# A change to a kernel

A Trainium2 kernel in raw Bass. Each change is traced through the code before it is run; then its result is given, and at the end why.

## The inputs

From the reference program:

~~~python
kernel_name = 'mk_macaron_d2_jaxref_r8_58c84e'
~~~

The reference program's inputs, by name, type and shape:

~~~text
L0_attn_x: float32 [32, 256, 128]
L0_attn_W_qkv: float32 [384, 128]
L0_attn_b_qkv: float32 [384]
L0_ffn_router_w: float32 [128, 8]
L0_ffn_w1: float32 [8, 128, 512]
L0_ffn_b1: float32 [8, 512]
L0_ffn_w2: float32 [8, 512, 128]
L0_ffn_b2: float32 [8, 128]
L0_ffn_gamma: float32 [8, 128]
L0_ffn_beta: float32 [8, 128]
L1_attn_w_q: float32 [128, 1024]
L1_attn_w_k: float32 [128, 1024]
L1_attn_w_v: float32 [128, 1024]
L1_attn_w_o: float32 [1024, 128]
L1_attn_rel_bias_table: float32 [32, 16]
L1_ffn_w_gate: float32 [352, 128]
L1_ffn_w_up: float32 [352, 128]
L1_ffn_w_down: float32 [128, 352]
~~~

## The kernel

This version passes the check below. Parts that the changes do not touch are left out, as marked.

~~~python
from contextlib import ExitStack
import math
import numpy as np
import concourse.bass as bass
import concourse.mybir as mybir
F32 = mybir.dt.float32
F16 = mybir.dt.float16
I32 = mybir.dt.int32
U32 = mybir.dt.uint32
ALU = mybir.AluOpType
ACT = mybir.ActivationFunctionType
AX = mybir.AxisListType
P = 128
D = 128
SEQ = 256
# ... lines 16 to 19 left out
GROUPS = TILES // GT
GN = GT * P
SEQ_TILES = SEQ // P
GROUP_SEQS = GN // SEQ
# ... lines 24 to 42 left out
    def sb(self, name, shape, dtype=F32):
        return self.stack.enter_context(self.nc.sbuf_tensor(self.prefix + name, shape, dtype))
    def ps(self, name, shape, dtype=F32):
        return self.stack.enter_context(self.nc.psum_tensor(self.prefix + name, shape, dtype))
    def sem(self, name):
        self.sems.append(self.stack.enter_context(self.nc.semaphore(self.prefix + name)))
        return self.sems[-1]
class Chain:
    def __init__(self, eng, sem):
        self.eng, self.sem, self.n = eng, sem, 0
# ... lines 53 to 72 left out
        self.rows, self.eps = rows, eps
# ... lines 74 to 80 left out
        for part in range(first_part, self.PARTS):
# ... lines 82 to 123 left out
        zT = m.sb("zT", [P, GN])
        qT = m.sb("qT", [P, GN])
        kT = m.sb("kT", [P, GN])
        val = m.sb("val", [P, GT, D])
# ... lines 128 to 137 left out
        o_ps = m.ps("o_ps", [P, GT, D])
# ... lines 139 to 143 left out
        q_done, k_done, v_done = m.sem("q_done"), m.sem("k_done"), m.sem("v_done")
# ... lines 145 to 284 left out
TOP_K = 2
# ... lines 286 to 291 left out
STEP = 8
STEPS = TILES // STEP
SET = 2
SET_TILES = SET * BLOCK_TILES
SETS = -(-(TOKENS * TOP_K // BLOCK_ROWS + EXPERTS - 1) // (2 * SET)) * 2
# ... lines 297 to 301 left out
RING = 4
# ... lines 303 to 323 left out
def route_tokens(nc, name, x_res, ident, a, w, dram_rows, scattered, stream):
    with ExitStack() as stack:
# ... lines 326 to 332 left out
        before = m.sb("before", [P, P], F16)
        ones = m.sb("ones", [P, P], F16)
# ... lines 335 to 338 left out
        zT = m.sb("zT", [P, STEP * P])
# ... lines 340 to 351 left out
        target = [m.sb(f"target{b}", [P, STEP, TOP_K], U32) for b in range(2)]
# ... lines 353 to 378 left out
        def step_pairs(eng, pair, behind_first=None):
# ... lines 380 to 505 left out
        def _(act):
            def normalise(j, s):
# ... lines 508 to 511 left out
                for r in range(STEP):
                    ins = act.activation(z[s][:, r:r + 1, 0, 0:D], x_res[:, bass.ds(i * STEP + r, 1), :], ACT.Identity,
                                         bias=shift[:, r:r + 1], scale=ln.rstd[:, r:r + 1])
# ... lines 515 to 521 left out
            def pair(j):
# ... lines 523 to 537 left out
        def _(pe):
# ... lines 539 to 559 left out
            def pair(j):
# ... lines 561 to 569 left out
        def _(pool):
            def pair(j):
# ... lines 572 to 584 left out
def run_experts(nc, name, ident, w, dram_rows, dram_results, returned):
    with ExitStack() as stack:
        m = Memory(nc, stack, name)
        z = [m.sb(f"z{b}", [P, SET_TILES, ROW]) for b in range(RING)]
        slot = [m.sb(f"slot{b}", [P, SET_TILES], U32) for b in range(RING)]
# ... lines 590 to 597 left out
        result = [m.sb(f"result{b}", [P, SET_TILES, D]) for b in range(2)]
# ... lines 599 to 601 left out
        o_ps = [m.ps(f"o_ps{b}", [P, SET_TILES, D]) for b in range(2)]
# ... lines 603 to 621 left out
        def early(n, first):
            return isinstance(n, int) and n < first
# ... lines 624 to 674 left out
        def _(pe):
# ... lines 676 to 709 left out
            pair = experts(mybir.EngineType.PE, 1, 2)
# ... lines 711 to 713 left out
            for n in range(SETS):
                following, pair = pair[:SET], pair[SET:]
                for b in range(SET):
# ... lines 717 to 721 left out
                    if b == 0 and not pair and n + 2 < SETS:
                        pair = experts(mybir.EngineType.PE, n + 2, min(2, SETS - n - 2))
                now = following
        @block.scalar
        def _(act):
# ... lines 727 to 731 left out
            def hidden(n, b, e):
                for half in range(HALVES):
                    act.wait_ge(h_done, (n * SET + b) * HALVES + (half + 1))
                    for c in range(half * 2, half * 2 + 2):
                        ins = act.activation(hT[:, b, c, :], h_ps[half][:, c % 2, :], ACT.Gelu, scale=1.0 / (EXPERT_Z_SCALE * W1_SCALE),
                                             bias=w["b1"][:, bass.ds(e, 1), c])
                    ins.then_inc(h_ready, 1)
            def pair(j):
# ... lines 740 to 863 left out
class Combine:
    HALVES = 2
    HALF = GT // HALVES
# ... lines 867 to 875 left out
    def load(self, sp, i, first):
        for h in range(self.HALVES):
# ... lines 878 to 883 left out
            rows = self.HALF * TOP_K
# ... lines 885 to 892 left out
    def weigh_second(self, act, i, first=0):
# ... lines 894 to 900 left out
    def add_first(self, v, i, first=0):
# ... lines 902 to 909 left out
    def add_second(self, eng, i, first=0):
# ... lines 911 to 916 left out
    def add(self, v, i, first=0):
# ... lines 918 to 937 left out
        self.scale = mem.sb(name + "_scale", [P, self.blocks])
        self.inverse = mem.sb(name + "_inverse", [P, self.blocks])
# ... lines 940 to 970 left out
class Fp4Stream:
    def __init__(self, mem, name, width, peak):
        self.width, self.blocks, self.peak = width, width // FP4_BLOCK, peak
        self.raised = mem.sb(name + "_raised", [P, self.blocks])
        self.scale = mem.sb(name + "_scale", [P, self.blocks])
        self.inverse = mem.sb(name + "_inverse", [P, self.blocks])
# ... lines 977 to 983 left out
        return v.tensor_reduce(self.peak, self.blocked(src), AX.X, ALU.max, apply_absolute_value=True)
# ... lines 985 to 990 left out
    def invert(self, v):
        return v.reciprocal(self.inverse[:], self.raised[:])
    def divide(self, eng, src, part=0, parts=1):
        at, size, blocks = self.width // parts * part, self.width // parts, self.blocks // parts
        inverse = self.inverse[:, part * blocks:(part + 1) * blocks]
        return eng.tensor_tensor(self.blocked(self.ratio[:, at:at + size]), self.blocked(src[:, at:at + size]),
                                 self.per_block(inverse, blocks), ALU.mult)
    def size(self, act, sized, part=0, parts=1):
        at, size = self.width // parts * part, self.width // parts
        return act.activation(sized, self.ratio[:, at:at + size], ACT.Abs, scale=STEP_SCALE)
    def round_up(self, v, sized, part=0, parts=1):
        at, size = self.width // parts * part, self.width // parts
        return v.scalar_tensor_tensor(self.steps[:, at:at + size], sized, ROUND, self.ratio[:, at:at + size], ALU.max, ALU.add)
    def round_back(self, v, sized, part=0, parts=1):
        at, size = self.width // parts * part, self.width // parts
        steps = self.steps[:, at:at + size]
        return v.scalar_tensor_tensor(steps, sized, ROUND, steps, ALU.max, ALU.subtract, reverse1=True)
    def rescale(self, eng, out):
        return eng.tensor_tensor(self.blocked(out), self.blocked(self.steps[:]), self.per_block(self.scale[:], self.blocks), ALU.mult)
class Fp4Weights:
# ... lines 1011 to 1013 left out
        self.w_up_gate, self.w_down, self.ident, self.a = w_up_gate, w_down, ident, a
        self.rows = m.sb("rows", [P, self.HALVES + INNER])
# ... lines 1016 to 1019 left out
    def load(self, sp):
# ... lines 1021 to 1025 left out
        sp.dma_start(self.rows[:, self.HALVES:self.HALVES + INNER], self.a["w_down"]).then_inc(self.loaded, 16)
    def zero(self, v):
        v.memset(self.rows[:], 0.0).then_inc(self.zeroed, 1)
    def quantise(self, v, chain):
# ... lines 1030 to 1033 left out
        self.quant.rescale(v, self.rows[:]).then_inc(self.quantised, 1)
# ... lines 1035 to 1045 left out
    def keep(self, act):
        act.wait_ge(self.turned, 3)
        for n in range(2):
            act.activation(self.w_up_gate[:, n * INNER:(n + 1) * INNER], self.t_ps[n][:, 0:INNER], ACT.Copy).then_inc(self.kept, 1)
        for c, (_, size) in enumerate(INNER_CHUNKS):
            act.activation(self.w_down[0:size, c, :], self.t_ps[2][0:size, c * P:(c + 1) * P], ACT.Copy).then_inc(self.kept, 1)
        act.wait_ge(self.kept, 2 + CHUNK_COUNT)
RAW_BESIDE_END = (8, 12, 28)
def fp4_ffn(nc, name, x_res, ident, w_up_gate, w_down, ln, raw_there, out_dram, attention):
    with ExitStack() as stack:
# ... lines 1056 to 1069 left out
        o_ps = m.ps("o_ps", [P, GT, D])
# ... lines 1071 to 1099 left out
        def _(v):
            chain = Chain(v, link)
            def z_scales(i):
# ... lines 1103 to 1108 left out
                quant_z.invert(v).then_inc(z_inverted, 1)
# ... lines 1110 to 1121 left out
            def h_scales(i):
# ... lines 1123 to 1125 left out
                quant_h.invert(v).then_inc(h_inverted, 1)
# ... lines 1127 to 1137 left out
            def add_output(i):
                v.wait_ge(o_done, i + 1)
                xg = x_res[:, bass.ds(i * GT, GT), :]
                v.scalar_tensor_tensor(xg, o_ps[:], 0.5, xg, ALU.mult, ALU.add).then_inc(o_free, 1)
# ... lines 1142 to 1215 left out
        def _(act):
            def normalise(i):
                if there(i, -1):
                    act.wait_ge(z_divided, i)
                for r in range(GT):
                    t = bass.ds(i * GT + r, 1)
                    ins = act.activation(z[:, r * D:(r + 1) * D], x_res[:, t, :].rearrange("p t d -> p (t d)"), ACT.Identity,
                                         bias=shift[:, t], scale=ln.rstd[:, t])
# ... lines 1224 to 1237 left out
            def z_turn(i):
# ... lines 1239 to 1241 left out
                act.activation(zqT[:], t_ps[:], ACT.Copy).then_inc(zqT_ready, 1)
# ... lines 1243 to 1247 left out
            def h_turn(i, r):
                act.wait_ge(h_turned, i * GT + (r + 1))
                act.activation(hqT[r % 2][:], t_ps[:, 0:CHUNK_COUNT * P].rearrange("p (c t) -> p c t", t=P),
                               ACT.Copy).then_inc(hqT_ready, 1)
# ... lines 1252 to 1285 left out
            last = GROUPS - 1
# ... lines 1287 to 1295 left out
        def _(pe):
# ... lines 1297 to 1341 left out
            def body(i):
                ahead, behind = there(i, 1), there(i, -1)
# ... lines 1344 to 1368 left out
            last = GROUPS - 1
# ... lines 1370 to 1374 left out
HEADS = 16
D_HEAD = 64
# ... lines 1377 to 1379 left out
QUAD = 4
QUADS = HEADS // QUAD
PROBS = 4
SCORES = 2
TURNS = 4
NEGS = 2
OUTPUTS = 2
# ... lines 1387 to 1399 stand in the diff
GROUP_PAIRS = GROUP_SEQS * HEADS // 2
DISTANCES = 2 * SEQ
class PositionBias:
    def __init__(self, nc, m, bias, a):
        self.bias, self.a = bias, a
        self.vec_dram = nc.dram_tensor("bias_by_distance", (HEADS, DISTANCES), F32, kind="Internal").ap()
# ... lines 1406 to 1418 left out
    def skew(self, sp):
        sp.wait_ge(self.written, 16)
        for t in range(SEQ_TILES):
            src = bass.AP(self.vec_dram.tensor, t * P, [[1, P], [DISTANCES, HEADS], [1, SEQ]])
            sp.dma_start(self.reversed[:, t, :, :], src).then_inc(self.skewed, 16)
# ... lines 1424 to 1426 left out
    def keep(self, act):
        act.wait_ge(self.picked, 1)
        act.activation(self.vec[:], self.vec_ps[0:HEADS, :], ACT.Copy).then_inc(self.kept, 1)
    def turn_round(self, act):
        act.wait_ge(self.skewed, 16 * SEQ_TILES)
        for t in range(SEQ_TILES):
            act.activation(self.bias[:, t, :, :], self.reversed[:, t, :, ::-1], ACT.Copy, scale=SCORE_SCALE).then_inc(self.bias_ready, 1)
        act.wait_ge(self.bias_ready, SEQ_TILES)
# ... lines 1435 to 1497 left out
class AttentionWeights:
# ... lines 1499 to 1502 left out
        self.wo = m.sb("wo", [P, HEADS // 2, D])
        self.loaded = m.sem("attention_loaded")
    def load(self, sp):
        sp.dma_start(self.w[:, Q], self.a["wq"]).then_inc(self.loaded, 16)
        sp.dma_start(self.w[:, K], self.a["wk"]).then_inc(self.loaded, 16)
        sp.dma_start(self.w[:, V], self.a["wv"]).then_inc(self.loaded, 16)
        sp.dma_start(self.wo[:], self.a["wo"]).then_inc(self.loaded, 16)
    def wait(self, eng):
        eng.wait_ge(self.loaded, self.LOADS)
def bias_attention(nc, name, x_res, ident, bias, norms, weights, raw_done):
    with ExitStack() as stack:
        m = Memory(nc, stack, name)
# ... lines 1515 to 1526 stand in the diff
        neg = [m.sb(f"neg{b}", [P, 2, SEQ_TILES, SEQ]) for b in range(NEGS)]
        neg_max = [m.sb(f"neg_max{b}", [P, 2, SEQ_TILES]) for b in range(NEGS)]
        raised = [m.sb(f"raised{b}", [P, 2, SEQ_TILES]) for b in range(NEGS)]
        prob = [m.sb(f"prob{b}", [P, 2, SEQ_TILES, SEQ]) for b in range(PROBS)]
# ... lines 1531 to 1537 stand in the diff
        s_ps = [m.ps(f"s_ps{b}", [P, SEQ_TILES, SEQ]) for b in range(2 * SCORES)]
        o_ps = [m.ps(f"o_ps{b}", [P, 2, SEQ]) for b in range(OUTPUTS)]
# ... lines 1540 to 1552 stand in the diff
        r_done, r_added = ([m.sem(f"r_{key}{b}") for b in range(GROUP_SEQS)] for key in ("done", "added"))
        carried, max_begun, taken = m.sem("carried"), m.sem("max_begun"), m.sem("taken")
        value_ready, ones_ready = m.sem("value_ready"), m.sem("ones_ready")
        block = stack.enter_context(nc.Block())
# ... lines 1557 to 1563 stand in the diff
        def early(i, p, n):
            return isinstance(i, int) and i * GROUP_PAIRS + p < n
        def pair_behind(i, p, n):
            return (i, p + n) if p + n < GROUP_PAIRS else (i + 1, p + n - GROUP_PAIRS)
        def pair_before(i, p, n):
            if p >= n:
                return (i, p - n)
            return None if first_group(i) else (i - 1, p - n + GROUP_PAIRS)
        def nth(i, p):
            return i * GROUP_PAIRS + (p + 1)
# ... lines 1574 to 1578 left out
        def turn_use(i, p):
            return i * (GROUP_PAIRS // TURNS) + (p // TURNS + 1)
        def qk_use(i, g, n):
            return i * (HEADS // 2) + (g * QUAD_PAIRS + n + 1)
        def v_use(i, g):
            return i * QUADS + (g + 1)
        def place(p):
            return p // QUAD, p % QUAD // QUAD_PAIRS, p % QUAD_PAIRS
# ... lines 1587 to 1596 stand in the diff
            def turn_high(i, p):
                sp.wait_ge(p_high[owner(p)], nth_high(i, p))
                sp.sem_inc(carried, 1)
                if not early(i, p, TURNS):
                    sp.wait_ge(o_done, nth(i, p) - TURNS)
                    sp.sem_inc(carried, 1)
                turn(p, HIGH)
            def turn_low(i, p):
                sp.wait_ge(p_low, nth(i, p))
                sp.sem_inc(carried, 1)
                turn(p, LOW)
            def turn(p, part):
                sp.dma_start_transpose(probT[p % TURNS][:, part].rearrange("p h t c q -> p (h t c) q"),
                                       parts[p % PROBS][:, part].rearrange("p h t n -> p (h t n)")).then_inc(turned[p % TURNS], 16)
            def copy_for_values(i):
                sp.wait_ge(z_low, i + 1)
                sp.sem_inc(carried, 1)
                if not first_group(i):
                    sp.wait_ge(v_done[0], v_use(i - 1, QUADS - 1))
                    sp.sem_inc(carried, 1)
                sp.dma_start(valueT[:], zT[:]).then_inc(value_ready, 16)
            def group(i, ahead):
                for p in range(GROUP_PAIRS):
                    turn_high(i, p)
                    turn_low(i, p)
                    if p == Z_PAIR and ahead:
                        copy_for_values(i + 1)
# ... lines 1624 to 1628 left out
        def _(v):
            chain = Chain(v, link)
            def biased_max(i, p):
                g, b, n = place(p)
                v.wait_ge(s_done, nth(i, p))
                if not early(i, p, NEGS):
                    v.wait_ge(exp_ready, nth(i, p) - NEGS)
                v.sem_inc(max_begun, 1)
                for h in range(2):
                    for t in range(SEQ_TILES):
                        ins = v.tensor_tensor_reduce(neg[p % NEGS][:, h, t, :], s_ps[p % SCORES * 2 + h][:, t, :], bias[:, t, g * QUAD + n * 2 + h, :],
                                                     -1.0 / SCORE_SCALE, HUGE, ALU.add, ALU.min, neg_max[p % NEGS][:, h, t:t + 1])
                ins.then_inc(max_done, 1)
            def raise_max(i, p):
                v.wait_ge(max_done, nth(i, p))
# ... lines 1644 to 1658 stand in the diff
            def normalise_output(i, p):
                g, b, n = place(p)
                v.wait_ge(wide_kept, nth(i, p))
                if (g, b, n) == (0, 1, 0) and not first_group(i):
                    v.wait_ge(r_done[1], i)
                v.sem_inc(max_begun, 1)
                v.tensor_tensor(outT[b][:, g * QUAD_PAIRS + n, :], o_ps[p % OUTPUTS][:, 0, :], inverse_wide[p % OUTPUTS][:], ALU.mult)\
                    .then_inc(o_kept, 1)
# ... lines 1667 to 1687 stand in the diff
                v.wait_ge(r_added[1], i + 1)
                v.sem_inc(max_begun, 1)
# ... lines 1690 to 1726 stand in the diff
            norms.raw(v, raw_done, TILES - raw_done, x_res)
            chain.link(v.memset(norms.tmp[:], 0.0))
            norms.statistics(v, chain, None, first_part=1)
            v.scalar_tensor_tensor(shift[:], norms.mv[:, :, 0], -1.0, norms.rstd[:], ALU.mult, ALU.mult).then_inc(stats_ready, 1)
            for of in (Q, K, V):
                v.wait_ge(w_split_high, of + 1)
# ... lines 1733 to 1758 stand in the diff
            def normalise(i):
                for r in range(GT):
# ... lines 1761 to 1776 stand in the diff
                    act.wait_ge(turned[p % TURNS], 32 * (turn_use(i, p) - 1))
                act.activation(parts[p % PROBS][:, HIGH], prob[p % PROBS][:], ACT.Copy).then_inc(p_high[BY_ACT], 1)
# ... lines 1779 to 1812 stand in the diff
            act.wait_ge(stats_ready, 1)
# ... lines 1814 to 1821 stand in the diff
        @block.gpsimd
        def _(pool):
            def high_part(i, p):
                pool.wait_ge(exp_ready, nth(i, p))
                if not early(i, p, PROBS):
# ... lines 1827 to 1833 stand in the diff
                                   parts[p % PROBS][:, HIGH].rearrange("p h t n -> p (h t n)"), ALU.subtract).then_inc(p_low, 1)
            def group(i):
                for p in range(GROUP_PAIRS):
                    if owner(p) == BY_POOL:
                        high_part(i, p)
                    low_part(i, p)
            pool.wait_ge(ones_ready, 1)
            group(0)
            loop_groups(pool, 1, GROUPS, group)
        @block.tensor
        def _(pe):
            def turn_z(i):
                pe.wait_ge(z_ready, i + 1)
                if not first_group(i):
                    pe.wait_ge(qk_low[Q], qk_use(i - 1, QUADS - 1, QUAD_PAIRS - 1))
                for r in range(GT):
                    ins = pe.transpose(first_ps[:, r * P:(r + 1) * P], z[:, r, :], ident[:])
                ins.then_inc(z_done, 1)
            def three_passes(out, lhsT, rhs):
# ... lines 1853 to 1887 stand in the diff
                    pe.wait_ge(qk_low[of], qk_use(i, g, n))
                if not early(i, p, SCORES):
                    pe.wait_ge(max_done, nth(i, p) - SCORES)
                toks = slice(b * SEQ, (b + 1) * SEQ)
                for t in range(SEQ_TILES):
                    rows = slice(b * SEQ + t * P, b * SEQ + (t + 1) * P)
# ... lines 1894 to 1899 left out
            def outputs(i, p):
                g, b, n = place(p)
                pe.wait_ge(v_low[b], v_use(i, g))
                if not early(i, p, OUTPUTS):
                    pe.wait_ge(o_kept, nth(i, p) - OUTPUTS)
                pe.wait_ge(turned[p % TURNS], 32 * turn_use(i, p))
                for c in range(SEQ_TILES):
                    for a, (v_part, p_part) in enumerate(PASSES):
                        for h in range(2):
                            cols = slice((n * 2 + h) * D_HEAD, (n * 2 + h + 1) * D_HEAD)
                            half = slice(h * D_HEAD, (h + 1) * D_HEAD)
                            pe.matmul(o_ps[p % OUTPUTS][half, 0, :].rearrange("p (t q) -> p t q", q=P), val[g % 2][:, v_part, b * SEQ_TILES + c, cols],
                                      probT[p % TURNS][:, p_part, h, :, c, :], start=c == 0 and a == 0,
                                      stop=c + 1 == SEQ_TILES and a + 1 == len(PASSES))
# ... lines 1914 to 1968 stand in the diff
            last = GROUPS - 1
# ... lines 1970 to 1977 stand in the diff
    def __init__(self, m, x_res, ident, x_dram, ident_dram):
        self.x_res, self.ident, self.x_dram, self.ident_dram = x_res, ident, x_dram, ident_dram
        self.ident_in = m.sem("ident_in")
        self.x_in = [m.sem(f"x_in{n}") for n in range(STREAM_PARTS)]
# ... lines 1982 to 1984 left out
    def load_ident(self, eng):
        eng.dma_start(self.ident[:], self.ident_dram).then_inc(self.ident_in, 16)
# ... lines 1987 to 1990 left out
def build(nc, a, out):
    x_dram = a["x"].rearrange("(t p) d -> p t d", p=P)
    out_dram = out.rearrange("(t p) d -> p t d", p=P)
    with ExitStack() as stack:
        m = Memory(nc, stack, "top_", clears=False)
        x_res = m.sb("x_res", [P, TILES, D])
        ident = m.sb("ident", [P, P])
# ... lines 1998 to 2000 left out
        bias = m.sb("bias", [P, SEQ_TILES, HEADS, SEQ])
# ... lines 2002 to 2029 left out
    half, exact = BUCKETS // 2, BUCKETS // 4
# ... lines 2031 to 2078 left out
~~~

## The check

Each version is built for the chip and then run in the instruction-level simulator with its race detector on. The run must end, and the outputs must be finite and agree with the reference within bounds. A version can fail by a data race, a semaphore race, a deadlock, NaN or inf, wrong values, a read of memory that it has not written, or a refusal by the build. The simulator fills memory that was never written with NaN and refuses most reads of bytes that still belong to an earlier tile.

## Change 1, to the kernel above

~~~diff
--- before.py
+++ after.py
@@ -1387,13 +1387,12 @@
 OUTPUT_LAG = 4
 Z_PAIR, RESULT_PAIRS = 10, (2, 6)
 OWNERS = BY_ACT, BY_POOL = range(2)
-HIGH_BY = (BY_ACT, BY_POOL)
+HIGH_BY = (BY_ACT, BY_POOL, BY_POOL, BY_POOL)
 Z_SCALE = 2.0 ** 8
 A_SCALE = 2.0 ** 4
 QK_SCALE = 2.0 ** 5
 VALUE_SCALE = 2.0 ** 4
 PROB_SCALE = 2.0 ** 11
-INVERSE_SCALE = 2.0 ** 19
 SCORE_SCALE = QK_SCALE * QK_SCALE
 QUAD_PAIRS = QUAD // 2
 Q, K, V = range(3)
@@ -1515,12 +1514,11 @@
         w, wo = weights.w, weights.wo
         w_high = m.sb("w_high", [P, 3, HEADS // 2, D], F16)
         w_low = m.sb("w_low", [P, 3, HEADS // 2, D], F16)
-        ident_half = m.sb("ident_half", [P, P], F16)
         z = m.sb("z", [P, GT, D])
         shift = m.sb("shift", [P, TILES])
         zT = m.sb("zT", [P, 2, GN], F16)
         valueT = m.sb("valueT", [P, 2, GN], F16)
-        ones = m.sb("ones", [P, 2, SEQ_TILES])
+        ones = m.sb("ones", [P, 1])
         raises = m.sb("raises", [P, 2, SEQ_TILES])
         qkT = [m.sb(f"qkT{b}", [P, 2, 2, QUAD_PAIRS, GN], F16) for b in range(2)]
         val = [m.sb(f"val{b}", [P, 2, GT, QUAD * D_HEAD], F16) for b in range(2)]
@@ -1531,7 +1529,6 @@
         total = [m.sb(f"total{b}", [P, 2, SEQ_TILES]) for b in range(PROBS)]
         inverse = [m.sb(f"inverse{b}", [P, 2, SEQ_TILES]) for b in range(PROBS)]
         inverse_wide = [m.sb(f"inverse_wide{b}", [P, SEQ]) for b in range(OUTPUTS)]
-        inverse_parts = [m.sb(f"inverse_parts{b}", [P, 2, SEQ_TILES, 2], F16) for b in range(PROBS)]
         parts = [m.sb(f"parts{b}", [P, 2, 2, SEQ_TILES, SEQ], F16) for b in range(PROBS)]
         probT = [m.sb(f"probT{b}", [P, 2, 2, SEQ_TILES, SEQ_TILES, P], F16) for b in range(TURNS)]
         outT = [m.sb(f"outT{b}", [P, HEADS // 2, SEQ]) for b in range(GROUP_SEQS)]
@@ -1540,13 +1537,13 @@
         first_ps = m.ps("first_ps", [P, 512])
         second_ps = m.ps("second_ps", [P, 512])
         link = m.sem("link")
-        w_split_high, w_split_low, ident_ready = m.sem("w_split_high"), m.sem("w_split_low"), m.sem("ident_ready")
+        w_split_high, w_split_low = m.sem("w_split_high"), m.sem("w_split_low")
         stats_ready, z_ready = m.sem("stats_ready"), m.sem("z_ready")
         z_done, z_high, z_low = m.sem("z_done"), m.sem("z_high"), m.sem("z_low")
         qk_done, qk_high, qk_low = ([m.sem(f"{of}_{key}") for of in ("q", "k")] for key in ("done", "high", "low"))
         v_done, v_high, v_low = ([m.sem(f"v{b}_{key}") for b in range(GROUP_SEQS)] for key in ("done", "high", "low"))
         s_done, max_done, max_ready, exp_ready = m.sem("s_done"), m.sem("max_done"), m.sem("max_ready"), m.sem("exp_ready")
-        inverted, inverse_high, inverse_ready = m.sem("inverted"), m.sem("inverse_high"), m.sem("inverse_ready")
+        inverse_ready = m.sem("inverse_ready")
         p_high, p_low = [m.sem(f"p_high{n}") for n in OWNERS], m.sem("p_low")
         turned = [m.sem(f"turned{b}") for b in range(TURNS)]
         o_done, wide_kept, o_kept = m.sem("o_done"), m.sem("wide_kept"), m.sem("o_kept")
@@ -1557,7 +1554,7 @@
         HIGH, LOW = range(2)
         PASSES = ((HIGH, HIGH), (HIGH, LOW), (LOW, HIGH))
         QK_RESCALE, V_RESCALE = QK_SCALE / (Z_SCALE * A_SCALE), VALUE_SCALE / (Z_SCALE * A_SCALE)
-        RESULT_RESCALE = 1.0 / (VALUE_SCALE * INVERSE_SCALE)
+        RESULT_RESCALE = 1.0 / VALUE_SCALE
         RAISE = math.log(PROB_SCALE)
         def first_group(i):
             return isinstance(i, int) and i == 0
@@ -1587,10 +1584,10 @@
         def follows(i, g):
             return (i, g + 1) if g + 1 < QUADS else (i + 1, 0)
         def projects(p, ahead):
-            return p % QUAD != QUAD_PAIRS and (p // QUAD + 1 < QUADS or ahead)
-        def slot_before(i, p, first, ahead):
+            return p // QUAD + 1 < QUADS or ahead
+        def step_before(i, p, first):
             if p > 0:
-                return (i, p - 1) if projects(p - 1, ahead) else None
+                return (i, p - 1)
             return None if first else (i - 1, GROUP_PAIRS - 1)
         @block.sync
         def _(sp):
@@ -1644,15 +1641,7 @@
                 v.scalar_tensor_tensor(raised[p % NEGS][:], neg_max[p % NEGS][:], 1.0, raises[:], ALU.mult, ALU.add).then_inc(max_ready, 1)
             def invert(i, p):
                 v.wait_ge(exp_ready, nth(i, p))
-                v.reciprocal(inverse[p % PROBS][:], total[p % PROBS][:]).then_inc(inverted, 1)
-            def keep_inverse_high(i, p):
-                v.wait_ge(inverted, nth(i, p))
-                v.scalar_tensor_tensor(inverse_parts[p % PROBS][:, HIGH], inverse[p % PROBS][:].rearrange("p h t -> p t h"), INVERSE_SCALE,
-                                       ones[:], ALU.mult, ALU.mult).then_inc(inverse_high, 1)
-            def keep_inverse_low(i, p):
-                v.wait_ge(inverse_high, nth(i, p))
-                v.scalar_tensor_tensor(inverse_parts[p % PROBS][:, LOW], inverse[p % PROBS][:].rearrange("p h t -> p t h"), INVERSE_SCALE,
-                                       inverse_parts[p % PROBS][:, HIGH], ALU.mult, ALU.subtract).then_inc(inverse_ready, 1)
+                v.reciprocal(inverse[p % PROBS][:], total[p % PROBS][:]).then_inc(inverse_ready, 1)
             def keep_wide(i, p):
                 v.wait_ge(o_done, nth(i, p))
                 v.tensor_scalar(inverse_wide[p % OUTPUTS][:], o_ps[p % OUTPUTS][:, 1, :], 1.0, None, ALU.mult).then_inc(wide_kept, 1)
@@ -1667,21 +1656,32 @@
             def keep_low_z(i):
                 v.wait_ge(z_high, i + 1)
                 v.scalar_tensor_tensor(zT[:, LOW, :], first_ps[:], Z_SCALE, zT[:, HIGH, :], ALU.mult, ALU.subtract).then_inc(z_low, 1)
-            def keep_low_qk(i, g, n):
-                for of, bank in ((Q, first_ps), (K, second_ps)):
-                    v.wait_ge(qk_high[of], qk_use(i, g, n))
-                    v.scalar_tensor_tensor(qkT[g % 2][:, LOW, of, n, :], bank[:], QK_RESCALE, qkT[g % 2][:, HIGH, of, n, :], ALU.mult, ALU.subtract)\
-                        .then_inc(qk_low[of], 1)
-            def keep_low_v(i, g):
-                for b, bank in ((1, second_ps), (0, first_ps)):
-                    v.wait_ge(v_high[b], v_use(i, g))
-                    rows = slice(b * SEQ_TILES, (b + 1) * SEQ_TILES)
-                    v.scalar_tensor_tensor(val[g % 2][:, LOW, rows, :].rearrange("p r c -> p (r c)"), bank[:], V_RESCALE,
-                                           val[g % 2][:, HIGH, rows, :].rearrange("p r c -> p (r c)"), ALU.mult, ALU.subtract).then_inc(v_low[b], 1)
-            def add_result(i, b):
+            def keep_low_qk(i, g, n, of):
+                v.wait_ge(qk_high[of], qk_use(i, g, n))
+                v.scalar_tensor_tensor(qkT[g % 2][:, LOW, of, n, :], (first_ps, second_ps)[of][:], QK_RESCALE, qkT[g % 2][:, HIGH, of, n, :],
+                                       ALU.mult, ALU.subtract).then_inc(qk_low[of], 1)
+            def keep_low_v(i, g, b):
+                v.wait_ge(v_high[b], v_use(i, g))
+                rows = slice(b * SEQ_TILES, (b + 1) * SEQ_TILES)
+                v.scalar_tensor_tensor(val[g % 2][:, LOW, rows, :].rearrange("p r c -> p (r c)"), (first_ps, second_ps)[b][:], V_RESCALE,
+                                       val[g % 2][:, HIGH, rows, :].rearrange("p r c -> p (r c)"), ALU.mult, ALU.subtract).then_inc(v_low[b], 1)
+            def keep_low_front(i, p):
+                target, j = follows(i, p // QUAD), p % QUAD
+                if j == 0:
+                    keep_low_qk(*target, 0, K)
+                elif j == 2:
+                    keep_low_qk(*target, 1, K)
+                elif j == 3:
+                    keep_low_v(*target, 1)
+            def keep_low_back(i, p):
+                target, j = follows(i, p // QUAD), p % QUAD
+                if j < 2:
+                    keep_low_qk(*target, j, Q)
+                elif j == 3:
+                    keep_low_v(*target, 0)
+            def add_result(i, b, bank):
                 v.wait_ge(r_done[b], i + 1)
                 xs = x_res[:, bass.ds(i * GT + b * SEQ_TILES, SEQ_TILES), :]
-                bank = (first_ps, second_ps)[b]
                 v.scalar_tensor_tensor(xs, bank[:, 0:SEQ_TILES * D].rearrange("p (t d) -> p t d", d=D), RESULT_RESCALE, xs, ALU.mult, ALU.add)\
                     .then_inc(r_added[b], 1)
             def statistics_behind(i):
@@ -1690,37 +1690,31 @@
                 norms.raw(v, i * GT, GT, x_res)
             def body(i, first, ahead):
                 for p in range(GROUP_PAIRS):
-                    g, j = p // QUAD, p % QUAD
-                    before = {n: pair_before(i, p, n) for n in (1, 2, 5)}
-                    if before[5]:
-                        keep_wide(*before[5])
-                    if before[2]:
-                        keep_inverse_high(*before[2])
-                    if before[5]:
-                        normalise_output(*before[5])
-                    if p + 1 < GROUP_PAIRS or ahead:
+                    ahead_one = p + 1 < GROUP_PAIRS or ahead
+                    behind_one, behind_five = pair_before(i, p, 1), pair_before(i, p, 5)
+                    step = step_before(i, p, first)
+                    if p == RESULT_PAIRS[0] + 1 and not first:
+                        add_result(i - 1, 0, first_ps)
+                    if p == RESULT_PAIRS[1] + 1 and not first:
+                        add_result(i - 1, 1, first_ps)
+                    if p == Z_PAIR + 1 and ahead:
+                        keep_low_z(i + 1)
+                    if step and (p == 0 or projects(p - 1, ahead)):
+                        keep_low_back(*step)
+                    if behind_five:
+                        keep_wide(*behind_five)
+                    if ahead_one:
                         biased_max(*pair_behind(i, p, 1))
-                    if before[2]:
-                        keep_inverse_low(*before[2])
-                    if p + 1 < GROUP_PAIRS or ahead:
+                    if behind_five:
+                        normalise_output(*behind_five)
+                    if ahead_one:
                         raise_max(*pair_behind(i, p, 1))
-                    if p == RESULT_PAIRS[0] + 1 and not first:
-                        add_result(i - 1, 0)
-                    if p == RESULT_PAIRS[1] + 1 and not first:
-                        add_result(i - 1, 1)
+                    if projects(p, ahead):
+                        keep_low_front(i, p)
+                    if behind_one:
+                        invert(*behind_one)
                     if p == RESULT_PAIRS[1] + 2 and not first:
                         statistics_behind(i - 1)
-                    if p == Z_PAIR + 1 and ahead:
-                        keep_low_z(i + 1)
-                    slot = slot_before(i, p, first, ahead)
-                    if slot:
-                        target, j = follows(slot[0], slot[1] // QUAD), slot[1] % QUAD
-                        if j < QUAD_PAIRS:
-                            keep_low_qk(*target, j)
-                        else:
-                            keep_low_v(*target)
-                    if before[1]:
-                        invert(*before[1])
             chain.restart()
             v.memset(raises[:], RAISE)
             v.memset(ones[:], 1.0).then_inc(ones_ready, 1)
@@ -1733,26 +1727,22 @@
                 v.scalar_tensor_tensor(w_low[:, of], w[:, of], A_SCALE, w_high[:, of], ALU.mult, ALU.subtract).then_inc(w_split_low, 1)
             keep_low_z(0)
             for n in range(QUAD_PAIRS):
-                keep_low_qk(0, 0, n)
+                for of in (Q, K):
+                    keep_low_qk(0, 0, n, of)
             biased_max(0, 0)
-            keep_low_v(0, 0)
+            for b in range(GROUP_SEQS):
+                keep_low_v(0, 0, b)
             raise_max(0, 0)
             body(0, True, True)
             loop_groups(v, 1, GROUPS - 1, lambda i: body(i, False, True))
             body(GROUPS - 1, False, False)
             last = GROUPS - 1
-            keep_wide(last, GROUP_PAIRS - 5)
-            normalise_output(last, GROUP_PAIRS - 5)
-            keep_inverse_high(last, GROUP_PAIRS - 2)
             invert(last, GROUP_PAIRS - 1)
-            keep_inverse_low(last, GROUP_PAIRS - 2)
-            keep_inverse_high(last, GROUP_PAIRS - 1)
-            keep_inverse_low(last, GROUP_PAIRS - 1)
-            for p in range(GROUP_PAIRS - 4, GROUP_PAIRS):
+            for p in range(GROUP_PAIRS - 5, GROUP_PAIRS):
                 keep_wide(last, p)
                 normalise_output(last, p)
-            for b in range(GROUP_SEQS):
-                add_result(last, b)
+            for b, bank in enumerate((first_ps, second_ps)):
+                add_result(last, b, bank)
             statistics_behind(last)
         @block.scalar
         def _(act):
@@ -1761,16 +1751,17 @@
                     t = bass.ds(i * GT + r, 1)
                     ins = act.activation(z[:, r:r + 1, :], x_res[:, t, :], ACT.Identity, bias=shift[:, t], scale=norms.rstd[:, t])
                 ins.then_inc(z_ready, 1)
-            def exponent(i, p):
-                act.wait_ge(max_ready, nth(i, p))
-                if not early(i, p, PROBS):
-                    act.wait_ge(p_low, nth(i, p) - PROBS)
-                    act.wait_ge(inverse_ready, nth(i, p) - PROBS)
-                for h in range(2):
-                    for t in range(SEQ_TILES):
-                        ins = act.activation(prob[p % PROBS][:, h, t, :], neg[p % NEGS][:, h, t, :], ACT.Exp, bias=raised[p % NEGS][:, h, t:t + 1],
-                                             scale=-1.0, accum_out=total[p % PROBS][:, h, t:t + 1])
-                ins.then_inc(exp_ready, 1)
+            def exponent(i, p, h):
+                if h == 0:
+                    act.wait_ge(max_ready, nth(i, p))
+                    if not early(i, p, PROBS):
+                        act.wait_ge(p_low, nth(i, p) - PROBS)
+                        act.wait_ge(inverse_ready, nth(i, p) - PROBS)
+                for t in range(SEQ_TILES):
+                    ins = act.activation(prob[p % PROBS][:, h, t, :], neg[p % NEGS][:, h, t, :], ACT.Exp, bias=raised[p % NEGS][:, h, t:t + 1],
+                                         scale=-1.0, accum_out=total[p % PROBS][:, h, t:t + 1])
+                if h == 1:
+                    ins.then_inc(exp_ready, 1)
             def high_part(i, p):
                 act.wait_ge(exp_ready, nth(i, p))
                 if not early(i, p, PROBS):
@@ -1779,34 +1770,44 @@
             def take_high_z(i):
                 act.wait_ge(z_done, i + 1)
                 act.activation(zT[:, HIGH, :], first_ps[:], ACT.Copy, scale=Z_SCALE).then_inc(z_high, 1)
-            def take_high_qk(i, g, n):
-                for of, bank in ((Q, first_ps), (K, second_ps)):
-                    act.wait_ge(qk_done[of], qk_use(i, g, n))
-                    act.activation(qkT[g % 2][:, HIGH, of, n, :], bank[:], ACT.Copy, scale=QK_RESCALE).then_inc(qk_high[of], 1)
-            def take_high_v(i, g):
-                for b, bank in ((1, second_ps), (0, first_ps)):
-                    act.wait_ge(v_done[b], v_use(i, g))
-                    rows = slice(b * SEQ_TILES, (b + 1) * SEQ_TILES)
-                    act.activation(val[g % 2][:, HIGH, rows, :].rearrange("p r c -> p (r c)"), bank[:], ACT.Copy, scale=V_RESCALE)\
-                        .then_inc(v_high[b], 1)
+            def take_high_qk(i, g, n, of):
+                act.wait_ge(qk_done[of], qk_use(i, g, n))
+                act.activation(qkT[g % 2][:, HIGH, of, n, :], (first_ps, second_ps)[of][:], ACT.Copy, scale=QK_RESCALE).then_inc(qk_high[of], 1)
+            def take_high_v(i, g, b):
+                act.wait_ge(v_done[b], v_use(i, g))
+                rows = slice(b * SEQ_TILES, (b + 1) * SEQ_TILES)
+                act.activation(val[g % 2][:, HIGH, rows, :].rearrange("p r c -> p (r c)"), (first_ps, second_ps)[b][:], ACT.Copy, scale=V_RESCALE)\
+                    .then_inc(v_high[b], 1)
+            def take_high_front(i, p):
+                target, j = follows(i, p // QUAD), p % QUAD
+                if j == 0:
+                    take_high_qk(*target, 0, K)
+                elif j == 2:
+                    take_high_qk(*target, 1, K)
+                elif j == 3:
+                    take_high_v(*target, 1)
+            def take_high_back(i, p):
+                target, j = follows(i, p // QUAD), p % QUAD
+                if j < 2:
+                    take_high_qk(*target, j, Q)
+                elif j == 3:
+                    take_high_v(*target, 0)
             def body(i, first, ahead):
                 for p in range(GROUP_PAIRS):
+                    step = step_before(i, p, first)
                     if p == Z_PAIR + 1 and ahead:
                         take_high_z(i + 1)
-                    slot = slot_before(i, p, first, ahead)
-                    if slot:
-                        target, j = follows(slot[0], slot[1] // QUAD), slot[1] % QUAD
-                        if j < QUAD_PAIRS:
-                            take_high_qk(*target, j)
-                        else:
-                            take_high_v(*target)
-                    exponent(i, p)
+                    if step and (p == 0 or projects(p - 1, ahead)):
+                        take_high_back(*step)
+                    exponent(i, p, 0)
+                    if projects(p, ahead):
+                        take_high_front(i, p)
+                    exponent(i, p, 1)
                     if p == Z_PAIR - 3 and ahead:
                         normalise(i + 1)
                     if owner(p) == BY_ACT:
                         high_part(i, p)
             act.preload_act_table_set("exp_and_others")
-            act.activation(ident_half[:], ident[:], ACT.Copy).then_inc(ident_ready, 1)
             weights.wait(act)
             for of in (Q, K, V):
                 act.activation(w_high[:, of], w[:, of], ACT.Copy, scale=A_SCALE).then_inc(w_split_high, 1)
@@ -1814,8 +1815,10 @@
             normalise(0)
             take_high_z(0)
             for n in range(QUAD_PAIRS):
-                take_high_qk(0, 0, n)
-            take_high_v(0, 0)
+                for of in (Q, K):
+                    take_high_qk(0, 0, n, of)
+            for b in range(GROUP_SEQS):
+                take_high_v(0, 0, b)
             body(0, True, True)
             loop_groups(act, 1, GROUPS - 1, lambda i: body(i, False, True))
             body(GROUPS - 1, False, False)
@@ -1827,7 +1830,7 @@
                     pool.wait_ge(turned[p % TURNS], 32 * (turn_use(i, p) - 1))
                 pool.sem_inc(taken, 1)
                 pool.tensor_scalar(parts[p % PROBS][:, HIGH].rearrange("p h t n -> p (h t n)"), prob[p % PROBS][:].rearrange("p h t n -> p (h t n)"),
-                                   ones[:, 0, 0:1], 1.0, ALU.mult, ALU.mult).then_inc(p_high[BY_POOL], 1)
+                                   ones[:], 1.0, ALU.mult, ALU.mult).then_inc(p_high[BY_POOL], 1)
             def low_part(i, p):
                 pool.wait_ge(p_high[owner(p)], nth_high(i, p))
                 pool.tensor_tensor(parts[p % PROBS][:, LOW].rearrange("p h t n -> p (h t n)"), prob[p % PROBS][:].rearrange("p h t n -> p (h t n)"),
@@ -1853,35 +1856,45 @@
                 for n, (left, right) in enumerate(PASSES):
                     ins = pe.matmul(out, lhsT[left], rhs[right], start=n == 0, stop=n + 1 == len(PASSES))
                 return ins
-            def project_qk(i, g, n):
+            def project_qk(i, g, n, of):
                 if n > 0:
-                    pe.wait_ge(qk_low[Q], qk_use(i, g, n) - 1)
-                    pe.wait_ge(qk_low[K], qk_use(i, g, n) - 1)
+                    pe.wait_ge(qk_low[of], qk_use(i, g, n) - 1)
                 elif g > 0 or not first_group(i):
-                    for b in range(GROUP_SEQS):
-                        pe.wait_ge(v_low[b], v_use(i, g) - 1)
+                    pe.wait_ge(v_low[of], v_use(i, g) - 1)
                 if (g, n) == (0, 0):
                     pe.wait_ge(z_low, i + 1)
-                for of, bank in ((Q, first_ps), (K, second_ps)):
-                    pair = g * QUAD_PAIRS + n
-                    three_passes(bank[:], [part[:, of, pair, :] for part in (w_high, w_low)], [zT[:, part, :] for part in (HIGH, LOW)])\
-                        .then_inc(qk_done[of], 1)
-            def project_v(i, g, src, z_behind):
-                for of in (Q, K):
-                    pe.wait_ge(qk_low[of], qk_use(i, g, QUAD_PAIRS - 1))
-                if not first_group(i):
-                    if g == 1:
-                        pe.wait_ge(r_added[0], i)
-                    if g == 2:
-                        pe.wait_ge(r_added[1], i)
-                if z_behind:
-                    pe.wait_ge(z_low, i + 2)
-                for b, bank in ((1, second_ps), (0, first_ps)):
-                    for t in range(SEQ_TILES):
-                        toks = slice((b * SEQ_TILES + t) * P, (b * SEQ_TILES + t + 1) * P)
-                        ins = three_passes(bank[:, t * QUAD * D_HEAD:(t + 1) * QUAD * D_HEAD], [src[:, part, toks] for part in (HIGH, LOW)],
-                                           [part[:, V, g * QUAD_PAIRS:(g + 1) * QUAD_PAIRS, :].rearrange("p n c -> p (n c)") for part in (w_high, w_low)])
-                    ins.then_inc(v_done[b], 1)
+                pair = g * QUAD_PAIRS + n
+                three_passes((first_ps, second_ps)[of][:], [part[:, of, pair, :] for part in (w_high, w_low)], [zT[:, part, :] for part in (HIGH, LOW)])\
+                    .then_inc(qk_done[of], 1)
+            def project_v(i, g, b, src):
+                pe.wait_ge(qk_low[b], qk_use(i, g, QUAD_PAIRS - 1))
+                if b == 0 and g in (1, 2) and not first_group(i):
+                    pe.wait_ge(r_added[g - 1], i)
+                for t in range(SEQ_TILES):
+                    toks = slice((b * SEQ_TILES + t) * P, (b * SEQ_TILES + t + 1) * P)
+                    ins = three_passes((first_ps, second_ps)[b][:, t * QUAD * D_HEAD:(t + 1) * QUAD * D_HEAD], [src[:, part, toks] for part in (HIGH, LOW)],
+                                       [part[:, V, g * QUAD_PAIRS:(g + 1) * QUAD_PAIRS, :].rearrange("p n c -> p (n c)") for part in (w_high, w_low)])
+                ins.then_inc(v_done[b], 1)
+            def project_front(i, p):
+                target, j = follows(i, p // QUAD), p % QUAD
+                if j == 0:
+                    project_qk(*target, 0, K)
+                elif j == 2:
+                    project_qk(*target, 1, K)
+                elif j == 3:
+                    if p == QUAD - 1:
+                        pe.wait_ge(value_ready, i * 16 + 16)
+                    if p == GROUP_PAIRS - 1:
+                        pe.wait_ge(value_ready, i * 16 + 32)
+                    project_v(*target, 1, valueT)
+            def project_back(i, p, ahead):
+                target, j = follows(i, p // QUAD), p % QUAD
+                if j < 2:
+                    project_qk(*target, j, Q)
+                elif j == 3:
+                    if p == Z_PAIR + 1 and ahead:
+                        pe.wait_ge(z_low, i + 2)
+                    project_v(*target, 0, valueT)
             def scores(i, p):
                 g, b, n = place(p)
                 for of in (Q, K):
@@ -1914,55 +1927,47 @@
             def spread_inverse(i, p):
                 pe.wait_ge(inverse_ready, nth(i, p))
                 for t in range(SEQ_TILES):
-                    for part in (HIGH, LOW):
-                        for h in range(2):
-                            half = slice(h * D_HEAD, (h + 1) * D_HEAD)
-                            each = inverse_parts[p % PROBS][:, part, t, h:h + 1].to_broadcast([P, D_HEAD])
-                            ins = pe.matmul(o_ps[p % OUTPUTS][half, 1, t * P:(t + 1) * P], each, ident_half[:], start=part == HIGH, stop=part == LOW)
+                    for h in range(2):
+                        half = slice(h * D_HEAD, (h + 1) * D_HEAD)
+                        each = inverse[p % PROBS][:, h, t:t + 1].to_broadcast([P, D_HEAD])
+                        ins = pe.matmul(o_ps[p % OUTPUTS][half, 1, t * P:(t + 1) * P], each, ident[:], start=True, stop=True)
                 ins.then_inc(o_done, 1)
-            def result(i, b, bank_free, uses):
-                pe.wait_ge(bank_free, uses)
+            def result(i, b, bank):
                 pe.wait_ge(o_kept, i * GROUP_PAIRS + (GROUP_PAIRS - QUAD_PAIRS * (GROUP_SEQS - 1 - b)))
                 for t in range(SEQ_TILES):
                     for n in range(HEADS // 2):
-                        ins = pe.matmul((first_ps, second_ps)[b][:, t * D:(t + 1) * D], outT[b][:, n, t * P:(t + 1) * P], wo[:, n, :],
+                        ins = pe.matmul(bank[:, t * D:(t + 1) * D], outT[b][:, n, t * P:(t + 1) * P], wo[:, n, :],
                                         start=n == 0, stop=n + 1 == HEADS // 2)
                 ins.then_inc(r_done[b], 1)
             def body(i, first, ahead):
                 for p in range(GROUP_PAIRS):
-                    g, j = p // QUAD, p % QUAD
+                    if projects(p, ahead):
+                        project_front(i, p)
                     if p + 2 < GROUP_PAIRS or ahead:
                         scores(*pair_behind(i, p, 2))
                     before = pair_before(i, p, OUTPUT_LAG)
                     if before:
                         outputs(*before)
                         spread_inverse(*before)
-                    if p == RESULT_PAIRS[0] and not first:
-                        result(i - 1, 0, qk_low[Q], qk_use(i, 1, QUAD_PAIRS - 1))
-                    if p == RESULT_PAIRS[1] and not first:
-                        result(i - 1, 1, qk_low[K], qk_use(i, 2, QUAD_PAIRS - 1))
+                    if p in RESULT_PAIRS and not first:
+                        b = RESULT_PAIRS.index(p)
+                        pe.wait_ge(qk_low[Q], qk_use(i, b + 1, QUAD_PAIRS - 1))
+                        result(i - 1, b, first_ps)
                     if p == Z_PAIR and ahead:
                         turn_z(i + 1)
                     if projects(p, ahead):
-                        target = follows(i, g)
-                        if j < QUAD_PAIRS:
-                            project_qk(*target, j)
-                        else:
-                            if p == QUAD - 1:
-                                pe.wait_ge(value_ready, i * 16 + 16)
-                            if p == GROUP_PAIRS - 1:
-                                pe.wait_ge(value_ready, i * 16 + 32)
-                            project_v(*target, valueT, p == Z_PAIR + 1 and ahead)
+                        project_back(i, p, ahead)
             weights.wait(pe)
             turn_z(0)
             pe.wait_ge(w_split_low, 2)
             for n in range(QUAD_PAIRS):
-                project_qk(0, 0, n)
+                for of in (Q, K):
+                    project_qk(0, 0, n, of)
             for p in range(SCORES):
                 scores(0, p)
             pe.wait_ge(w_split_low, 3)
-            project_v(0, 0, zT, False)
-            pe.wait_ge(ident_ready, 1)
+            for b in range(GROUP_SEQS):
+                project_v(0, 0, b, zT)
             body(0, True, True)
             loop_groups(pe, 1, GROUPS - 1, lambda i: body(i, False, True))
             body(GROUPS - 1, False, False)
@@ -1970,8 +1975,9 @@
             for p in range(GROUP_PAIRS - OUTPUT_LAG, GROUP_PAIRS):
                 outputs(last, p)
                 spread_inverse(last, p)
-            for b in range(GROUP_SEQS):
-                result(last, b, v_low[b], v_use(last, QUADS - 1))
+            for b, bank in enumerate((first_ps, second_ps)):
+                pe.wait_ge(v_low[b], v_use(last, QUADS - 1))
+                result(last, b, bank)
 PHASES = ("M0", "A0", "M1", "C1", "F0", "A1", "F1")
 STREAM_PARTS = 4
 class Stream:
~~~

### Trace

1. Inventory, in diff order.
 - Constants: `HIGH_BY` goes from two entries to four, and `INVERSE_SCALE` goes.
 - Buffers: `ident_half` and `inverse_parts` go; `ones` becomes `[P, 1]`.
 - Semaphores: `ident_ready`, `inverted` and `inverse_high` go. `RESULT_RESCALE` loses its factor.
 - `projects` and `step_before`: projections now run at all four p of a quad.
 - DVE: `invert` increments `inverse_ready`. `keep_low_*` is split per bank into front and back, `add_result` takes a bank, and body and tail are reordered.
 - ACT: `exponent` is split by h, `take_high_*` is split, and the front part sits between the halves.
 - Pool: the `ones[:]` operand.
 - PE: `project_front` runs before `scores` and `outputs`, `project_back` after them. `spread_inverse` uses fp32 `inverse` and `ident`. Both in-loop results use `first_ps`.

2. Sizes. `first_ps` is `[P, 512]` and holds GN columns, so GN = 512, GT = 4, GROUP_SEQS = 2, GROUP_PAIRS = 16. QUAD = 4, QUAD_PAIRS = 2, OUTPUT_LAG = 4. `place(p)` gives g = p//4, b = p%4//2, n = p%2.

3. Do the inverse changes hold? Pair p uses `inverse[p % 4]`. `invert(p)` runs at DVE step p+1, after `keep_wide(p-4)` in that same step, which waits `o_done >= nth(p) - 4`. That increment sits on the last matmul of `spread_inverse(p-4)`, so the old slot has been read. `spread_inverse` waits `inverse_ready`. Operands are fp32 on both sides, and output halves start at partitions 0 and 64. One full-contraction matmul per region has start and stop both set. The scale 2^19 disappears from both the inverse and `RESULT_RESCALE`. This closes.

4. `ones` is `[P, 1]`, fully memset before `ones_ready`, and Pool waits for it. As a per-partition scalar it fits. `HIGH_BY` now gives one pair in four to ACT, if `owner` cycles over it; `owner` and `nth_high` are left out, so their counts cannot be checked here.

5. Is each projection bank free when rewritten? Q and V0 use `first_ps`; K and V1 use `second_ps`. For n = 0, `pe.wait_ge(v_low[of], v_use(i, g) - 1)` covers the preceding V use of the same bank. For n = 1, `qk_low[of]` at use - 1 covers n = 0. `project_v` waits `qk_low[b]` at n = 1. All match bank by bank.

6. The other users of `first_ps`: the result at p = 2 waits `qk_low[Q]` for quad 1, n = 1, projected by the back part at p = 1. p = 6 likewise follows p = 5. V0 at p = 3 and p = 7 waits `r_added[0]` and `r_added[1]` at i. `turn_z` at p = 10 waits Q of quad 3, n = 1, from p = 9, and V0 at p = 11 waits `z_low >= i + 2`. These close.

7. Does the `qkT` reuse hold? K of quad g+1 is projected at p = 4g. The last scores of quad g-1 are pair 4g-1, issued at p = 4g-3, hence earlier in PE order. The Trainium skill states that matmuls start and complete in program order, so `qk_done` follows those reads. `scores` for pair 4g+5 at p = 4g+3 needs K n = 1 from the front at 4g+2, which ACT and DVE handle in their step 4g+2. No cycle shows: DVE's `biased_max(4g+3)` before it needs scores issued at 4g+1.

8. Does the same argument hold for `val`? The writer on ACT is `act.activation(val[g % 2][:, HIGH, rows, :]...)` after `act.wait_ge(v_done[b], v_use(i, g))`. The reader on PE is `outputs`, with `val[g % 2][:, v_part, b * SEQ_TILES + c, cols]`. Take group 0, p = 7. `project_front(0, 7)` has j = 3 and target (0, 2), so it runs `project_v(0, 2, 1, valueT)`, whose last matmul increments `v_done[1]` to 3. Only afterwards does PE issue `scores(0, 9)`, and then `outputs(0, 3)`, since `pair_before(0, 7, 4)` is (0, 3).

9. `place(3)` is (0, 1, 1), so `outputs(0, 3)` reads `val[0]` rows 2 and 3, columns 128 to 255, HIGH and LOW. `take_high_front(0, 7)` calls `take_high_v(0, 2, 1)`, writing `val[2 % 2] = val[0]`, HIGH, rows 2 and 3, all columns. It waits only `v_done[1] >= 3`, signalled before the read is issued. The bytes overlap.

10. Could an earlier ACT wait order the two? `exponent(0, 7, 0)` waits `max_ready >= 8`, `p_low >= 4` and `inverse_ready >= 4`. `max_ready` 8 comes from DVE step 6, whose furthest output wait is `keep_wide(0, 1)`, `o_done` 2. `p_low` 4 needs pair 3's low part and, through it, its high part; `inverse_ready` 4 comes from DVE step 4. ACT's earlier `high_part` waits concern pairs up to 6 and at most `turned` of pairs up to 2, whose DMAs are `early` and do not wait for `o_done`. None includes `o_done >= 4`, the end of pair 3's outputs.

11. Can PE be held so that the read always comes first? No: the increment precedes the read in PE's own stream. `outputs(0, 3)` also waits `turned[3] >= 32`, a DMA that may land later, widening the window. The LOW write by `keep_low_front(0, 7)` waits only `v_high[1]`. In DVE step 7 the output wait is `keep_wide(0, 2)`, `o_done` 3, so it is unordered too.

12. Other trips. At p = 3 of group 0 the target is quad 1 in `val[1]`, unused so far, so nothing is hit. At p = 11, `outputs(0, 7)` reads `val[1]` rows 2 and 3 while V1 of quad 3 is drained there; p = 15, and p = 3 of later groups, repeat it. The V0 half is safe: its last reader is pair 4g-3, at p = 4g+1, before the projection at 4g+3. In the removed code both V projections stood after `outputs`, and their `v_done` carried that ordering.

13. `valueT` reuse: the copy waits `v_done[0]` for quad 3, and V0 is issued after V1, so both reads are done. Closed.

14. Weighing: no build refusal or cycle shows in the printed lines. The unordered write of `val[0]` rows 2 and 3 against pair 3's output matmuls exists on every schedule, first at group 0, p = 7. Stale or new values there could also spoil numbers, but the race detector should report the missing order first. The forecast is a data race in SBUF.

Verdict before the run: it fails with a data race (chance of passing: 4 in 100).

### Result

The version failed with a data race.

~~~text
RaceCondition: Single-core race (core 0)
WRITE(p5_val0) without proper synchronization with prior op READ(p5_val0) which is PE instruction #5275, but this WRITE is only synchronized with PE instructions through #5260.
Prior Instruction I-25370 :  PE Matmult out=[dt.float32@p5_o_ps1_set:[[512, 64], [1, 256]]] in=[dt.float16@p5_probT3_set+1024:[[2048, 128], [256, 2], [1, 128]], dt.float16@p5_val0_set+640:[[2048, 128], [1, 64]]] start_tensor_calc=False stop_tensor_calc=False tile_size=(128, 64) tile_position=(0, 0) 
Current Instruction I-24248 : ACT Activation wait:S[p5_v1_done]>=3 out=[dt.float16@p5_val0_set+512:[[2048, 128], [1, 512]]] in=[dt.float32@p5_second_ps_set:[[512, 128], [1, 512]], 0, 0.00390625, 0] func=ActivationFunctionType.Copy  update:S[p5_v1_high]++1
~~~

## Trying a fix

Steps 8 to 10 found it: ACT waits `p5_v1_done` >= 3 and writes `p5_val0` while PE #5275 reads; ACT's ordering stops at #5260. ACT needs `o_done`. The same slip: the DVE tail's `invert` overwrites `inverse[3]` before `keep_wide(last, 11)` proves `spread_inverse(last, 11)` finished.

~~~diff
--- before.py
+++ after.py
@@ -1738,6 +1738,8 @@
             body(GROUPS - 1, False, False)
             last = GROUPS - 1
+            keep_wide(last, GROUP_PAIRS - 5)
+            normalise_output(last, GROUP_PAIRS - 5)
             invert(last, GROUP_PAIRS - 1)
-            for p in range(GROUP_PAIRS - 5, GROUP_PAIRS):
+            for p in range(GROUP_PAIRS - 4, GROUP_PAIRS):
                 keep_wide(last, p)
                 normalise_output(last, p)
@@ -1786,4 +1788,6 @@
                     take_high_qk(*target, 1, K)
                 elif j == 3:
+                    if not early(i, p, OUTPUT_LAG):
+                        act.wait_ge(o_done, nth(i, p) - OUTPUT_LAG)
                     take_high_v(*target, 1)
             def take_high_back(i, p):
~~~

`o_done` at `nth(i, p) - 4` covers pairs 3, 7, 11 and the previous group's 15; `v_high[1]` carries the order to the LOW write. The new risk is a cycle, yet those outputs need no ACT or DVE work from the current step. In the tail, pair 11's outputs are issued in PE step 15, before pair 15's inverse is needed. The left-out `owner` and `nth_high` counts remain the main doubt, so a pass is likely. Chance of passing: 87 in 100.

The patched version passed the check.

The pass bears out both edits together; no run tested either alone, and a chip did not run it. The patch cures both faults and keeps the early V1 projection on PE. It gives up an overlap: ACT's V1 drain, and the second `exponent` half behind it, now wait for outputs four pairs back. `o_done` also covers `spread_inverse`, slightly more than the `val` reads need. The doubt about `owner` rested on left-out lines.

## Why change 1 failed

The code and message decide: an increment orders only what PE issued before it. `project_v` formerly stood after `outputs`, so `v_done` covered the reads. For the tail, `exp_ready` does not prove the old inverse read; `keep_wide` formerly preceded the inversion. A chip could be harmed (not run): the Trainium skill's architecture overview says engines synchronise only through semaphores, so values still to be read may be replaced.

The trace in hindsight. The forecast was right; steps 8 to 10 decided it.

Step 3 is false in the tail: "`invert(p)` runs at DVE step p+1, after `keep_wide(p-4)` in that same step". For pair 15 of the last group, `invert(last, GROUP_PAIRS - 1)` stood before `keep_wide(last, 11)`; DVE had waited only for pair 10's output. The trace missed this second race, and the message did not report it. The patched version inverts after `keep_wide` and `normalise_output` of pair 11.

Step 4 left `owner` and `nth_high` open. The patched version passed with `HIGH_BY` at four entries, so the check found no fault in their counts, though their lines stay unseen.

To carry over. When a projection moves ahead of a reader on the same queue, check whether its increment still follows the last read of the buffer that its consumer overwrites, or whether another wait of the consumer covers that read, and check peeled tails apart from the loop body.
